# A change to a kernel

A Trainium2 kernel in Tile. Each change is traced through the code before it is run; then its result is given, and at the end why.

## The inputs

The reference program's inputs, by name, type and shape:

~~~text
x: float32 [4096, 512]
adj: float32 [4096, 4096]
L0_gnn_W: float32 [512, 512]
L0_gnn_b: float32 [512]
L0_gnn_src_proj: float32 [1, 8, 64]
L0_gnn_trg_proj: float32 [1, 8, 64]
L1_gnn_Wks: float32 [8, 512, 64]
L1_gnn_Wqs: float32 [8, 512, 64]
L1_gnn_Wvs: float32 [8, 512, 64]
L1_gnn_Wo: float32 [8, 64, 512]
~~~

## The kernel

This version passes the check below.

~~~python
from contextlib import ExitStack
import concourse.bass as bass
import concourse.tile as tile
from concourse import mybir
from concourse._compat import with_exitstack
from concourse.masks import make_identity
F32 = mybir.dt.float32
AF = mybir.ActivationFunctionType
ALU = mybir.AluOpType
AX = mybir.AxisListType
PSUM = bass.MemoryType.PSUM
DRAM = bass.MemoryType.DRAM
P = 128
EPS = 1e-5
SLOPE = 0.01
BIG = 1e16
FMAX = 3.4028234663852886e38
@with_exitstack
def kernel_body(
    ctx: ExitStack,
    tc: tile.TileContext,
    x: bass.AP,
    adj: bass.AP,
    w0: bass.AP,
    b0: bass.AP,
    src_proj: bass.AP,
    trg_proj: bass.AP,
    wks: bass.AP,
    wqs: bass.AP,
    wvs: bass.AP,
    wo: bass.AP,
    out: bass.AP,
):
    nc = tc.nc
    N, DM = x.shape
    H, D = src_proj.shape[1:]
    HD = H * D
    NB = N // P
    KC = DM // P
    HC = HD // P
    HG = H // 2
    GW = HG * D
    RPT = P // H
    assert DM == 512 and HD == 512 and N % 2048 == 0
    const = ctx.enter_context(tc.tile_pool(name="const", bufs=1))
    dram = ctx.enter_context(tc.tile_pool(name="dram", bufs=1, space=DRAM))
    ident = const.tile([P, P], F32, name="ident")
    make_identity(nc, ident)
    eps = const.tile([P, 1], F32, name="eps")
    nc.gpsimd.memset(eps, EPS)
    d1_d = dram.tile([P, NB, HD], F32, name="d1_d")
    trg_d = dram.tile([NB * H, P], F32, name="trg_d")
    x1_d = dram.tile([N, DM], F32, name="x1_d")
    q_d = dram.tile([P, HC, N], F32, name="q_d")
    def normed(pool, xt):
        stats = pool.tile([P, 6], F32, name="stats")
        nc.vector.bn_stats(stats, xt)
        mv = pool.tile([P, 2], F32, name="mv")
        nc.vector.bn_aggr(mv, stats)
        rstd = pool.tile([P, 1], F32, name="rstd")
        nc.scalar.activation(rstd, mv[:, 1:2], AF.Sqrt, bias=eps)
        nc.vector.reciprocal(rstd, rstd)
        hn = pool.tile([P, DM], F32, name="hn")
        nc.vector.tensor_scalar(hn, xt, mv[:, 0:1], rstd, ALU.subtract, ALU.mult)
        return hn
    l0 = ExitStack()
    keep = l0.enter_context(tc.tile_pool(name="l0keep", bufs=1))
    src = keep.tile([P, NB, H], F32, name="src")
    with tc.tile_pool(name="p0c", bufs=1) as pc, tc.tile_pool(name="p0", bufs=3) as pw, tc.tile_pool(
        name="p0t", bufs=3, space=PSUM
    ) as pst, tc.tile_pool(name="p0m", bufs=3, space=PSUM) as psm:
        wn = pc.tile([P, HC, DM], F32, name="wn")
        nc.sync.dma_start(wn, w0.rearrange("(c p) i -> p c i", p=P))
        bb = pc.tile([P, HD], F32, name="bb")
        nc.sync.dma_start(bb, b0.partition_broadcast(P))
        proj = pc.tile([P, 2, HD], F32, name="proj")
        nc.sync.dma_start(proj[:, 0, :], src_proj.rearrange("x h d -> (x h d)").partition_broadcast(P))
        nc.sync.dma_start(proj[:, 1, :], trg_proj.rearrange("x h d -> (x h d)").partition_broadcast(P))
        trg = pc.tile([P, NB, H], F32, name="trg")
        wt = pc.tile([P, KC, HD], F32, name="wt")
        for kc in range(KC):
            tp = pst.tile([P, 512], F32, tag="tp", name="wtp")
            for c in range(HC):
                nc.tensor.transpose(tp[:, bass.ts(c, P)], wn[:, c, bass.ts(kc, P)], ident)
            nc.vector.tensor_copy(wt[:, kc, :], tp)
        for rb in range(NB):
            xt = pw.tile([P, DM], F32, name="xt")
            nc.sync.dma_start(xt, x[bass.ts(rb, P), :])
            hn = normed(pw, xt)
            tp = pst.tile([P, 512], F32, tag="tp", name="htp")
            for kc in range(KC):
                nc.tensor.transpose(tp[:, bass.ts(kc, P)], hn[:, bass.ts(kc, P)], ident)
            hT = pw.tile([P, DM], F32, name="hT")
            nc.scalar.activation(hT, tp, AF.Relu)
            mp = psm.tile([P, HD], F32, name="mp")
            for kc in range(KC):
                nc.tensor.matmul(
                    mp, lhsT=hT[:, bass.ts(kc, P)], rhs=wt[:, kc, :],
                    start=(kc == 0), stop=(kc == KC - 1),
                )
            d1 = pw.tile([P, HD], F32, name="d1")
            nc.vector.tensor_add(d1, mp, bb)
            nc.sync.dma_start(d1_d[:, rb, :], d1)
            pr = pw.tile([P, 2, HD], F32, name="pr")
            for s in range(2):
                nc.gpsimd.tensor_mul(pr[:, s, :], d1, proj[:, s, :])
            for s, dst in ((0, src), (1, trg)):
                nc.vector.tensor_reduce(
                    dst[:, rb, :], pr[:, s, :].rearrange("p (h d) -> p h d", d=D), AX.X, ALU.add
                )
        trg_rows = trg.rearrange("p rb h -> p (rb h)")
        for k in range(NB // RPT):
            tp = pst.tile([P, 512], F32, tag="tp", name="ttp")
            nc.tensor.transpose(tp[:, :P], trg_rows[:, bass.ts(k, P)], ident)
            tt = pw.tile([P, P], F32, name="tt")
            nc.vector.tensor_copy(tt, tp[:, :P])
            nc.sync.dma_start(trg_d[bass.ts(k, P), :], tt)
    HALF = N // 2
    with tc.tile_pool(name="a0k", bufs=1) as pk, tc.tile_pool(name="a0a", bufs=4) as pa, tc.tile_pool(
        name="a0t", bufs=5
    ) as pt, tc.tile_pool(name="a0p", bufs=3) as pp, tc.tile_pool(name="a0s", bufs=3) as psb, tc.tile_pool(
        name="a0tr", bufs=3, space=PSUM
    ) as ptr, tc.tile_pool(name="a0o", bufs=2, space=PSUM) as po:
        def scores0(trg_b, adj_rows, src_col):
            ts_, nm2, sm2 = [], psb.tile([P, 2], F32, name="nm2"), psb.tile([P, 2], F32, name="sm2")
            for f in range(2):
                t = pt.tile([P, HALF], F32, name="t")
                nc.scalar.activation(t, trg_b[:, bass.ts(f, HALF)], AF.Identity, bias=src_col)
                nc.vector.scalar_tensor_tensor(t, t, SLOPE, t, ALU.mult, ALU.max)
                nc.vector.tensor_tensor_reduce(
                    out=t, in0=t, in1=adj_rows[f], scale=-1.0, scalar=FMAX,
                    op0=ALU.add, op1=ALU.min, accum_out=nm2[:, f : f + 1],
                )
                ts_.append(t)
            nm = psb.tile([P, 1], F32, name="nm")
            nc.vector.tensor_reduce(nm, nm2, AX.X, ALU.min)
            for f in range(2):
                nc.scalar.activation(
                    ts_[f], ts_[f], AF.Exp, bias=nm, scale=-1.0, accum_out=sm2[:, f : f + 1]
                )
            return ts_, sm2
        def gather0(g, rb, hh, xt, v, ts_, sm2):
            o = po.tile([P, D], F32, name="o")
            nq = N // 1024
            for q in range(nq):
                tr = ptr.tile([P, 1024], F32, name="tr")
                per = nq // 2
                for j in range(8):
                    nc.tensor.transpose(
                        tr[:, bass.ts(j, P)],
                        ts_[q // per][:, bass.ds((q % per) * 1024 + j * P, P)], ident,
                    )
                pT = pp.tile([P, 1024], F32, name="pT")
                if q % 4 == 3:
                    nc.vector.tensor_copy(pT, tr)
                else:
                    nc.scalar.copy(pT, tr)
                for j in range(8):
                    mb = q * 8 + j
                    nc.tensor.matmul(
                        o, lhsT=pT[:, bass.ts(j, P)], rhs=v[:, mb, bass.ts(hh, D)],
                        start=(mb == 0), stop=(mb == NB - 1),
                    )
            den = psb.tile([P, 1], F32, name="den")
            nc.vector.tensor_reduce(den, sm2, AX.X, ALU.add)
            nc.vector.reciprocal(den, den)
            cols = xt[:, bass.ts(hh, D)]
            nc.vector.scalar_tensor_tensor(cols, o, den, cols, ALU.mult, ALU.add)
            if hh == HG - 1:
                nc.sync.dma_start(x1_d[bass.ts(rb, P), bass.ts(g, GW)], xt)
        pending = None
        for g in range(2):
            trg_b = []
            v = pk.tile([P, NB, GW], F32, name="v")
            for hh in range(HG):
                tb = pk.tile([P, N], F32, tag=f"tb{hh}", name=f"tb{hh}")
                nc.sync.dma_start(
                    tb.rearrange("p (rb n) -> p rb n", n=P),
                    trg_d.rearrange("(rb h) n -> h rb n", h=H)[g * HG + hh].partition_broadcast(P),
                )
                trg_b.append(tb)
            nc.sync.dma_start(v, d1_d[:, :, bass.ts(g, GW)])
            for rb in range(NB):
                halves = []
                for f in range(2):
                    a = pa.tile([P, HALF], F32, name="a")
                    nc.sync.dma_start(a, adj[bass.ts(rb, P), bass.ts(f, HALF)])
                    halves.append(a)
                xt = psb.tile([P, GW], F32, name="xt")
                nc.sync.dma_start(xt, x[bass.ts(rb, P), bass.ts(g, GW)])
                for hh in range(HG):
                    ts_, sm2 = scores0(trg_b[hh], halves, src[:, rb, g * HG + hh : g * HG + hh + 1])
                    if pending is not None:
                        gather0(*pending)
                    pending = (g, rb, hh, xt, v, ts_, sm2)
        gather0(*pending)
    l0.close()
    k_d = dram.tile([P, HC, N], F32, name="k_d")
    v_d = dram.tile([P, NB, HD], F32, name="v_d")
    att_d = dram.tile([N, HD], F32, name="att_d")
    with tc.tile_pool(name="p2c", bufs=1) as pc, tc.tile_pool(name="p2", bufs=2) as pw, tc.tile_pool(
        name="p2b", bufs=2
    ) as pb, tc.tile_pool(name="p2t", bufs=3, space=PSUM) as pst, tc.tile_pool(
        name="p2m", bufs=4, space=PSUM
    ) as psm:
        ws = []
        for nm_, w in (("wk", wks), ("wq", wqs), ("wv", wvs)):
            wt = pc.tile([P, KC, HD], F32, name=nm_)
            for h in range(H):
                nc.scalar.dma_start(
                    wt[:, :, bass.ts(h, D)], w[h].rearrange("(kc p) d -> p kc d", p=P)
                )
            ws.append(wt)
        wk, wq, wv = ws
        for nb in range(N // 512):
            hT = pb.tile([P, KC, 512], F32, name="hT")
            for j in range(4):
                rb = nb * 4 + j
                xt = pw.tile([P, DM], F32, name="xt")
                nc.sync.dma_start(xt, x1_d[bass.ts(rb, P), :])
                hn = normed(pw, xt)
                tp = pst.tile([P, KC, P], F32, name="tp")
                for kc in range(KC):
                    nc.tensor.transpose(tp[:, kc, :], hn[:, bass.ts(kc, P)], ident)
                nc.scalar.activation(hT[:, :, bass.ts(j, P)], tp, AF.Relu)
            qs = pb.tile([P, HC, 512], F32, name="qs")
            ks = pb.tile([P, HC, 512], F32, name="ks")
            for c in range(HC):
                for w, kind in ((wk, 0), (wq, 1)):
                    mp = psm.tile([P, 512], F32, tag="mp", name="mp")
                    for kc in range(KC):
                        nc.tensor.matmul(
                            mp, lhsT=w[:, kc, bass.ts(c, P)], rhs=hT[:, kc, :],
                            start=(kc == 0), stop=(kc == KC - 1),
                        )
                    if kind == 0:
                        nc.vector.tensor_copy(ks[:, c, :], mp)
                    else:
                        nc.scalar.mul(qs[:, c, :], mp, -1.0 / D**0.5)
            nc.sync.dma_start(q_d[:, :, bass.ts(nb, 512)], qs)
            nc.sync.dma_start(k_d[:, :, bass.ts(nb, 512)], ks)
            vs = pb.tile([P, 4, HD], F32, name="vs")
            for j in range(4):
                mp = psm.tile([P, 512], F32, tag="mp", name="mpv")
                for kc in range(KC):
                    nc.tensor.matmul(
                        mp, lhsT=hT[:, kc, bass.ts(j, P)], rhs=wv[:, kc, :],
                        start=(kc == 0), stop=(kc == KC - 1),
                    )
                nc.vector.tensor_copy(vs[:, j, :], mp)
            nc.sync.dma_start(v_d[:, bass.ts(nb, 4), :], vs)
    CH = 1024
    NCH = N // CH
    GR = 2
    NG = NB // GR
    STEPS = GR * NCH
    MB = NB // STEPS
    LEAD = STEPS + 1
    PR = 2 * D
    with tc.tile_pool(name="a1w", bufs=1) as pk, tc.tile_pool(name="a1kv", bufs=NCH) as pkv, tc.tile_pool(
        name="a1a", bufs=9
    ) as pa, tc.tile_pool(name="a1t", bufs=24) as pt, tc.tile_pool(name="a1p", bufs=7) as pp, tc.tile_pool(
        name="a1q", bufs=3
    ) as pq, tc.tile_pool(name="a1x", bufs=1) as px, tc.tile_pool(name="a1s", bufs=12) as psb, tc.tile_pool(
        name="a1sc", bufs=3, space=PSUM
    ) as psc, tc.tile_pool(name="a1tr", bufs=4, space=PSUM) as ptr, tc.tile_pool(
        name="a1o", bufs=1, space=PSUM
    ) as po:
        wot = pk.tile([P, HC, DM], F32, name="wot")
        nc.scalar.dma_start(wot, wo.rearrange("h d o -> (h d) o").rearrange("(c p) o -> p c o", p=P))
        class Group:
            def __init__(self, c, g):
                self.c, self.g = c, g
                self.t = {}
                self.nm = {}
                self.pT = {}
        kv = {c: ([], []) for c in range(HC)}
        def load_keys(c, q):
            k = pkv.tile([P, CH], F32, name="kc")
            nc.sync.dma_start(k, k_d[:, c, bass.ts(q, CH)])
            kv[c][0].append(k)
        def load_values(c, q):
            v = pkv.tile([P, CH // P, PR], F32, name="vc")
            nc.sync.dma_start(v, v_d[:, bass.ts(q, CH // P), bass.ts(c, PR)])
            kv[c][1].append(v)
        def load_queries(G):
            G.q = pq.tile([P, GR * P], F32, name="q")
            nc.sync.dma_start(G.q, q_d[:, G.c, bass.ts(G.g, GR * P)])
        def penalty(G, r, q):
            rb = G.g * GR + r
            a = pa.tile([P, CH], F32, name="a")
            nc.sync.dma_start(a, adj[bass.ts(rb, P), bass.ts(q, CH)])
            if rb * P // CH == q:
                diag = a[:, bass.ds(rb * P - q * CH, P)]
                nc.gpsimd.tensor_scalar(diag, diag, 0.0, None, ALU.max)
                nc.vector.tensor_max(diag, diag, ident)
            nc.gpsimd.tensor_scalar(a, a, 0.0, -1.0, ALU.max, ALU.add)
            nc.gpsimd.tensor_scalar(a, a, -BIG, None, ALU.mult)
            return a
        def scores(G, r, q, half):
            if half == 0:
                G.t[r, q] = [pt.tile([P, CH], F32, name="t") for _ in range(2)]
                if q == 0:
                    G.nm[r] = [psb.tile([P, 2 * NCH], F32, name="nm8") for _ in range(2)]
            ks = kv[G.c][0]
            sc = [psc.tile([P, 512], F32, name="sc") for _ in range(2)]
            for h in range(2):
                nc.tensor.matmul(
                    sc[h],
                    lhsT=G.q[h * D : (h + 1) * D, bass.ts(r, P)],
                    rhs=ks[q][h * D : (h + 1) * D, bass.ts(half, 512)],
                    start=True, stop=True,
                )
            return sc
        def masked(G, r, q, half, sc, a):
            for h in range(2):
                cols = bass.ts(half, 512)
                nc.vector.tensor_tensor_reduce(
                    out=G.t[r, q][h][:, cols], in0=sc[h], in1=a[:, cols], scale=1.0, scalar=FMAX,
                    op0=ALU.add, op1=ALU.min, accum_out=G.nm[r][h][:, 2 * q + half : 2 * q + half + 1],
                )
        def smallest(G, r):
            for h in range(2):
                nm = psb.tile([P, 1], F32, name="nm")
                nc.vector.tensor_reduce(nm, G.nm[r][h], AX.X, ALU.min)
                G.nm[r, h] = nm
            if r == 0:
                G.sm = psb.tile([P, GR * 2, NCH], F32, name="sm")
        def exps(G, r, q):
            for h in range(2):
                t = G.t[r, q][h]
                nc.scalar.activation(
                    t, t, AF.Exp, bias=G.nm[r, h], scale=-1.0, accum_out=G.sm[:, r * 2 + h, q : q + 1]
                )
        def turned(G, i):
            trs = []
            for b in range(MB):
                mb = i * MB + b
                q, at = mb * P // CH, mb * P % CH
                tr = ptr.tile([P, 512], F32, tag="tr", name="tr")
                for h in range(2):
                    for r in range(GR):
                        nc.tensor.transpose(
                            tr[:, bass.ts(h * GR + r, P)], G.t[r, q][h][:, bass.ds(at, P)], ident
                        )
                trs.append(tr)
            return trs
        def taken(G, i, trs, b):
            pT = pp.tile([P, 512], F32, name="pT")
            if b == MB - 1:
                nc.vector.tensor_copy(pT, trs[b])
            else:
                nc.scalar.copy(pT, trs[b])
            G.pT[i, b] = pT
        def weighted(G, i):
            vs = kv[G.c][1]
            if i == 0:
                G.o = po.tile([P, GR * P], F32, name="o")
            for b in range(MB):
                mb = i * MB + b
                q, at = mb * P // CH, mb % (CH // P)
                pT = G.pT.pop((i, b))
                for h in range(2):
                    nc.tensor.matmul(
                        G.o[h * D : (h + 1) * D, :],
                        lhsT=vs[q][:, at, bass.ts(h, D)],
                        rhs=pT[:, bass.ts(h, GR * P)],
                        start=(mb == 0), stop=(mb == NB - 1),
                    )
        def finish(G):
            oT = px.tile([P, GR * P], F32, name="oT")
            nc.scalar.copy(oT, G.o)
            den = psb.tile([P, GR * 2], F32, name="den")
            nc.vector.tensor_reduce(den, G.sm, AX.X, ALU.add)
            nc.vector.reciprocal(den, den)
            back = ptr.tile([P, 512], F32, tag="tr", name="back")
            for r in range(GR):
                nc.tensor.transpose(back[:, bass.ts(r, P)], oT[:, bass.ts(r, P)], ident)
            att = px.tile([P, GR * 2, D], F32, name="att")
            nc.vector.tensor_mul(
                att, back[:, : GR * P].rearrange("p (u d) -> p u d", d=D),
                den.unsqueeze(2).to_broadcast([P, GR * 2, D]),
            )
            nc.sync.dma_start(
                att_d[bass.ts(G.g, GR * P), bass.ts(G.c, PR)].rearrange("(r p) d -> p r d", p=P),
                att.rearrange("p (r h) d -> p r (h d)", h=2),
            )
        def project(rb):
            xt = px.tile([P, DM], F32, name="xt")
            nc.sync.dma_start(xt, x1_d[bass.ts(rb, P), :])
            at = px.tile([P, HD], F32, name="at")
            nc.sync.dma_start(at, att_d[bass.ts(rb, P), :])
            tr = ptr.tile([P, 512], F32, tag="tr", name="atr")
            for c in range(HC):
                nc.tensor.transpose(tr[:, bass.ts(c, P)], at[:, bass.ts(c, P)], ident)
            aT = px.tile([P, HD], F32, name="aT")
            nc.scalar.copy(aT, tr)
            o = ptr.tile([P, 512], F32, tag="tr", name="oo")
            for c in range(HC):
                nc.tensor.matmul(
                    o, lhsT=aT[:, bass.ts(c, P)], rhs=wot[:, c, :], start=(c == 0), stop=(c == HC - 1)
                )
            nc.vector.tensor_add(xt, xt, o)
            nc.sync.dma_start(out[bass.ts(rb, P), :], xt)
        groups = [Group(c, g) for c in range(HC) for g in range(NG)]
        with tc.manual_schedule():
            pens = {}
            def prefetch(n):
                if n < len(groups) * STEPS:
                    G, k = groups[n // STEPS], n % STEPS
                    if k == 0:
                        load_queries(G)
                    pens[n] = penalty(G, k // NCH, k % NCH)
            AHEAD = 5
            for q in range(NCH):
                load_keys(0, q)
                load_values(0, q)
            for n in range(AHEAD):
                prefetch(n)
            for s in range(len(groups) * STEPS + LEAD + 1):
                prefetch(s + AHEAD)
                c, at = divmod(s + NCH - 1, NG * STEPS)
                if 0 < c < HC and at < NCH:
                    load_keys(c, at)
                c, at = divmod(s - LEAD - 1 + STEPS - 3, NG * STEPS)
                if 0 < c < HC and at < STEPS and at % 2 == 0:
                    load_values(c, at // 2)
                make = s < len(groups) * STEPS
                if make:
                    G, k = groups[s // STEPS], s % STEPS
                    r, q = k // NCH, k % NCH
                n = s - LEAD
                turn = 0 <= n < len(groups) * STEPS
                if turn:
                    T, i = groups[n // STEPS], n % STEPS
                    trs = turned(T, i)
                if make:
                    sc = scores(G, r, q, 0)
                if turn:
                    for b in range(MB):
                        taken(T, i, trs, b)
                if make:
                    masked(G, r, q, 0, sc, pens[s])
                if n >= 1:
                    W, w = groups[(n - 1) // STEPS], (n - 1) % STEPS
                    weighted(W, w)
                if make:
                    sc = scores(G, r, q, 1)
                    masked(G, r, q, 1, sc, pens.pop(s))
                    if q == NCH - 1:
                        smallest(G, r)
                e = s - NCH
                if 0 <= e < len(groups) * STEPS:
                    exps(groups[e // STEPS], e % STEPS // NCH, e % STEPS % NCH)
                if n >= 1 and w == STEPS - 1:
                    finish(W)
                    if W.c == HC - 1 and W.g > 0:
                        for r in range(GR):
                            project((W.g - 1) * GR + r)
            for r in range(GR):
                project((NG - 1) * GR + r)
_INS = [
    "x", "adj", "L0_gnn_W", "L0_gnn_b", "L0_gnn_src_proj", "L0_gnn_trg_proj",
    "L1_gnn_Wks", "L1_gnn_Wqs", "L1_gnn_Wvs", "L1_gnn_Wo",
]
def kernel(**inputs):
    import numpy as _np
    import concourse.bacc as _bacc
    import concourse.tile as _tile
    from concourse import mybir as _mybir
    from concourse.bass_utils import run_bass_kernel_spmd as _run
    nc = _bacc.Bacc("TRN2", target_bir_lowering=False, num_devices=1)
    arrays, args = {}, []
    for name in _INS:
        a = _np.ascontiguousarray(inputs[name])
        arrays[f"in_{name}_dram"] = a
        args.append(nc.dram_tensor(f"in_{name}_dram", a.shape, _mybir.dt.from_np(a.dtype), kind="ExternalInput").ap())
    shape = tuple(inputs["x"].shape)
    args.append(nc.dram_tensor("out_0_dram", shape, F32, kind="ExternalOutput").ap())
    with _tile.TileContext(nc) as tc:
        kernel_body(tc, *args)
    r = _run(nc, [arrays], core_ids=[0])
    return r.results[0]["out_0_dram"]
~~~

## The check

Each version is built for the chip and then run in the instruction-level simulator with its race detector on. The run must end, and the outputs must be finite and agree with the reference within bounds. A version can fail by a data race, a semaphore race, a deadlock, NaN or inf, wrong values, a read of memory that it has not written, or a refusal by the build. The simulator fills memory that was never written with NaN and refuses most reads of bytes that still belong to an earlier tile. Tile gives a tile its slot at its first write; tiles of one tag take their slots in the order in which the code first writes them, while other ready work may be reordered; a deadlock over slots is found when the kernel is built. The race detector takes semaphore waits and drains, with what follows from them, as order. Queue order serves between TensorE's matmuls and transposes, except in the row-tile case below; on another engine it does not order a compute instruction's write after an earlier compute instruction's read, whatever the distance. It also counts as data races, when nothing orders them, two engines on one PSUM bank and 32-partition quadrant, reads included; two matmuls from different row tiles of one tiling mode into one bank and quadrant; and two Pool instructions in which different Q7 cores both read or both write the same 16 partitions, the cores being counted from each operand's start partition. A wait on an engine's compute instruction covers its earlier compute instructions. Most reads of SBUF or PSUM bytes last written under another tensor's name are refused, padding included.

## Change 1, to the kernel above

~~~diff
--- before.py
+++ after.py
@@ -49,7 +49,7 @@
     eps = const.tile([P, 1], F32, name="eps")
     nc.gpsimd.memset(eps, EPS)
     d1_d = dram.tile([P, NB, HD], F32, name="d1_d")
-    trg_d = dram.tile([NB * H, P], F32, name="trg_d")
+    trg_d = dram.tile([H, N], F32, name="trg_d")
     x1_d = dram.tile([N, DM], F32, name="x1_d")
     q_d = dram.tile([P, HC, N], F32, name="q_d")
     def normed(pool, xt):
@@ -114,90 +114,181 @@
             nc.tensor.transpose(tp[:, :P], trg_rows[:, bass.ts(k, P)], ident)
             tt = pw.tile([P, P], F32, name="tt")
             nc.vector.tensor_copy(tt, tp[:, :P])
-            nc.sync.dma_start(trg_d[bass.ts(k, P), :], tt)
-    HALF = N // 2
-    with tc.tile_pool(name="a0k", bufs=1) as pk, tc.tile_pool(name="a0a", bufs=4) as pa, tc.tile_pool(
-        name="a0t", bufs=5
-    ) as pt, tc.tile_pool(name="a0p", bufs=3) as pp, tc.tile_pool(name="a0s", bufs=3) as psb, tc.tile_pool(
+            for j in range(RPT):
+                nc.sync.dma_start(trg_d[:, bass.ts(k * RPT + j, P)], tt[j * H : (j + 1) * H, :])
+    CH = 2048
+    NCH = N // CH
+    GR = 2
+    NG = NB // GR
+    PR = 2 * D
+    PAIRS = H // 2
+    STEPS = GR * 2 * NCH
+    MB = NB // STEPS
+    TW = 1024
+    LEAD = STEPS + 1
+    with tc.tile_pool(name="a0k", bufs=1) as pk, tc.tile_pool(name="a0v", bufs=4) as pv, tc.tile_pool(
+        name="a0a", bufs=3
+    ) as pa, tc.tile_pool(name="a0t", bufs=14) as pt, tc.tile_pool(name="a0p", bufs=4) as pp, tc.tile_pool(
+        name="a0x", bufs=1
+    ) as px, tc.tile_pool(name="a0s", bufs=4) as psb, tc.tile_pool(
         name="a0tr", bufs=3, space=PSUM
     ) as ptr, tc.tile_pool(name="a0o", bufs=2, space=PSUM) as po:
-        def scores0(trg_b, adj_rows, src_col):
-            ts_, nm2, sm2 = [], psb.tile([P, 2], F32, name="nm2"), psb.tile([P, 2], F32, name="sm2")
-            for f in range(2):
-                t = pt.tile([P, HALF], F32, name="t")
-                nc.scalar.activation(t, trg_b[:, bass.ts(f, HALF)], AF.Identity, bias=src_col)
-                nc.vector.scalar_tensor_tensor(t, t, SLOPE, t, ALU.mult, ALU.max)
-                nc.vector.tensor_tensor_reduce(
-                    out=t, in0=t, in1=adj_rows[f], scale=-1.0, scalar=FMAX,
-                    op0=ALU.add, op1=ALU.min, accum_out=nm2[:, f : f + 1],
-                )
-                ts_.append(t)
-            nm = psb.tile([P, 1], F32, name="nm")
-            nc.vector.tensor_reduce(nm, nm2, AX.X, ALU.min)
-            for f in range(2):
-                nc.scalar.activation(
-                    ts_[f], ts_[f], AF.Exp, bias=nm, scale=-1.0, accum_out=sm2[:, f : f + 1]
-                )
-            return ts_, sm2
-        def gather0(g, rb, hh, xt, v, ts_, sm2):
-            o = po.tile([P, D], F32, name="o")
-            nq = N // 1024
-            for q in range(nq):
-                tr = ptr.tile([P, 1024], F32, name="tr")
-                per = nq // 2
-                for j in range(8):
-                    nc.tensor.transpose(
-                        tr[:, bass.ts(j, P)],
-                        ts_[q // per][:, bass.ds((q % per) * 1024 + j * P, P)], ident,
-                    )
-                pT = pp.tile([P, 1024], F32, name="pT")
-                if q % 4 == 3:
+        class Group:
+            def __init__(self, c, g):
+                self.c, self.g = c, g
+                self.t = {}
+                self.nm = {}
+                self.pT = {}
+        feats = {c: [] for c in range(PAIRS)}
+        targets = {}
+        rows_of_adj = {}
+        def load_targets(c):
+            targets[c] = []
+            for h in range(2):
+                tb = pk.tile([P, N], F32, tag=f"tb{h}", name=f"tb{h}")
+                nc.sync.dma_start(tb, trg_d[2 * c + h].partition_broadcast(P))
+                targets[c].append(tb)
+        def load_feats(c, q):
+            per = NB // 4
+            v = pv.tile([P, per, PR], F32, name="v")
+            nc.sync.dma_start(v, d1_d[:, bass.ts(q, per), bass.ts(c, PR)])
+            feats[c].append(v)
+        def load_adj(G, r, f):
+            a = pa.tile([P, CH], F32, name="a")
+            nc.sync.dma_start(a, adj[bass.ts(G.g * GR + r, P), bass.ts(f, CH)])
+            rows_of_adj[G, r, f] = a
+        def leaky(G, r, h, f):
+            t = pt.tile([P, CH], F32, name="t")
+            rb = G.g * GR + r
+            nc.scalar.activation(
+                t, targets[G.c][h][:, bass.ts(f, CH)], AF.Prelu,
+                bias=src[:, rb, 2 * G.c + h : 2 * G.c + h + 1], alpha=SLOPE,
+            )
+            G.t[r, h, f] = t
+        def masked(G, r, h, f):
+            t = G.t[r, h, f]
+            if f == 0:
+                G.nm[r, h] = psb.tile([P, NCH + 1], F32, name="nm2")
+            nm = G.nm[r, h]
+            nc.vector.tensor_tensor_reduce(
+                out=t, in0=t, in1=rows_of_adj[G, r, f], scale=-1.0, scalar=FMAX,
+                op0=ALU.add, op1=ALU.min, accum_out=nm[:, f : f + 1],
+            )
+            if f == NCH - 1:
+                nc.vector.tensor_reduce(nm[:, NCH : NCH + 1], nm[:, :NCH], AX.X, ALU.min)
+            if (r, h, f) == (0, 0, 0):
+                G.sm = psb.tile([P, GR * 2, NCH], F32, name="sm")
+        def exps(G, r, h, f):
+            t = G.t[r, h, f]
+            u = r * 2 + h
+            nc.scalar.activation(
+                t, t, AF.Exp, bias=G.nm[r, h][:, NCH : NCH + 1], scale=-1.0,
+                accum_out=G.sm[:, u, f : f + 1],
+            )
+        def turned(G, i):
+            trs = []
+            for b in range(MB):
+                mb = i * MB + b
+                f, at = mb * P // CH, mb * P % CH
+                if b % 2 == 0:
+                    tr = ptr.tile([P, TW], F32, name="tr")
+                    trs.append(tr)
+                for h in range(2):
+                    for r in range(GR):
+                        nc.tensor.transpose(
+                            tr[:, bass.ts(b % 2 * 4 + h * GR + r, P)], G.t[r, h, f][:, bass.ds(at, P)], ident
+                        )
+            return trs
+        def taken(G, i, trs):
+            for j, tr in enumerate(trs):
+                pT = pp.tile([P, TW], F32, name="pT")
+                if j == 1 and i % 3 == 1:
+                    nc.scalar.copy(pT, tr)
+                else:
                     nc.vector.tensor_copy(pT, tr)
-                else:
-                    nc.scalar.copy(pT, tr)
-                for j in range(8):
-                    mb = q * 8 + j
+                G.pT[i, j] = pT
+        def weighted(G, i):
+            if i == 0:
+                G.o = po.tile([P, GR * P], F32, name="o")
+            for b in range(MB):
+                mb = i * MB + b
+                pT = G.pT[i, b // 2]
+                for h in range(2):
                     nc.tensor.matmul(
-                        o, lhsT=pT[:, bass.ts(j, P)], rhs=v[:, mb, bass.ts(hh, D)],
+                        G.o[h * D : (h + 1) * D, :],
+                        lhsT=feats[G.c][mb // (NB // 4)][:, mb % (NB // 4), bass.ts(h, D)],
+                        rhs=pT[:, bass.ts(b % 2 * 2 + h, GR * P)],
                         start=(mb == 0), stop=(mb == NB - 1),
                     )
-            den = psb.tile([P, 1], F32, name="den")
-            nc.vector.tensor_reduce(den, sm2, AX.X, ALU.add)
+        def finish(G):
+            rows, cols = bass.ts(G.g, GR * P), bass.ts(G.c, PR)
+            xt = px.tile([P, GR, PR], F32, name="xt")
+            nc.sync.dma_start(xt, x[rows, cols].rearrange("(r p) d -> p r d", p=P))
+            oT = px.tile([P, GR * P], F32, name="oT")
+            nc.vector.tensor_copy(oT, G.o)
+            den = psb.tile([P, GR * 2], F32, name="den")
+            nc.vector.tensor_reduce(den, G.sm, AX.X, ALU.add)
             nc.vector.reciprocal(den, den)
-            cols = xt[:, bass.ts(hh, D)]
-            nc.vector.scalar_tensor_tensor(cols, o, den, cols, ALU.mult, ALU.add)
-            if hh == HG - 1:
-                nc.sync.dma_start(x1_d[bass.ts(rb, P), bass.ts(g, GW)], xt)
-        pending = None
-        for g in range(2):
-            trg_b = []
-            v = pk.tile([P, NB, GW], F32, name="v")
-            for hh in range(HG):
-                tb = pk.tile([P, N], F32, tag=f"tb{hh}", name=f"tb{hh}")
-                nc.sync.dma_start(
-                    tb.rearrange("p (rb n) -> p rb n", n=P),
-                    trg_d.rearrange("(rb h) n -> h rb n", h=H)[g * HG + hh].partition_broadcast(P),
-                )
-                trg_b.append(tb)
-            nc.sync.dma_start(v, d1_d[:, :, bass.ts(g, GW)])
-            for rb in range(NB):
-                halves = []
-                for f in range(2):
-                    a = pa.tile([P, HALF], F32, name="a")
-                    nc.sync.dma_start(a, adj[bass.ts(rb, P), bass.ts(f, HALF)])
-                    halves.append(a)
-                xt = psb.tile([P, GW], F32, name="xt")
-                nc.sync.dma_start(xt, x[bass.ts(rb, P), bass.ts(g, GW)])
-                for hh in range(HG):
-                    ts_, sm2 = scores0(trg_b[hh], halves, src[:, rb, g * HG + hh : g * HG + hh + 1])
-                    if pending is not None:
-                        gather0(*pending)
-                    pending = (g, rb, hh, xt, v, ts_, sm2)
-        gather0(*pending)
+            back = ptr.tile([P, TW], F32, tag="tr", name="back")
+            for r in range(GR):
+                nc.tensor.transpose(back[:, bass.ts(r, P)], oT[:, bass.ts(r, P)], ident)
+            att = px.tile([P, GR * 2, D], F32, name="att")
+            nc.vector.tensor_mul(
+                att, back[:, : GR * P].rearrange("p (u d) -> p u d", d=D),
+                den.unsqueeze(2).to_broadcast([P, GR * 2, D]),
+            )
+            nc.gpsimd.tensor_add(xt, xt, att.rearrange("p (r h) d -> p r (h d)", h=2))
+            nc.sync.dma_start(x1_d[rows, cols].rearrange("(r p) d -> p r d", p=P), xt)
+        groups = [Group(c, g) for c in range(PAIRS) for g in range(NG)]
+        total = len(groups) * STEPS
+        def step(n):
+            k = n % STEPS
+            return groups[n // STEPS], k // (2 * NCH), k // NCH % 2, k % NCH
+        with tc.manual_schedule():
+            load_targets(0)
+            for q in range(4):
+                load_feats(0, q)
+            AHEAD = 3
+            for n in range(AHEAD):
+                G, r, h, f = step(n)
+                if h == 0:
+                    load_adj(G, r, f)
+            leaky(*step(0))
+            for s in range(total + LEAD + 1):
+                n = s + AHEAD
+                if n < total:
+                    G, r, h, f = step(n)
+                    if h == 0:
+                        load_adj(G, r, f)
+                c, at = divmod(s + 1, NG * STEPS)
+                if 0 < c < PAIRS and at == 0:
+                    load_targets(c)
+                c, at = divmod(s - LEAD - 1 + STEPS - 3, NG * STEPS)
+                if 0 < c < PAIRS and at < STEPS and at % 2 == 0:
+                    load_feats(c, at // 2)
+                n = s - LEAD
+                turn = 0 <= n < total
+                if turn:
+                    T, i = groups[n // STEPS], n % STEPS
+                    trs = turned(T, i)
+                if 0 <= s - 2 < total:
+                    exps(*step(s - 2))
+                if s < total:
+                    masked(*step(s))
+                if s + 1 < total:
+                    leaky(*step(s + 1))
+                if turn:
+                    taken(T, i, trs)
+                if n >= 1:
+                    W, w = groups[(n - 1) // STEPS], (n - 1) % STEPS
+                    weighted(W, w)
+                    if w == STEPS - 1:
+                        finish(W)
     l0.close()
     k_d = dram.tile([P, HC, N], F32, name="k_d")
     v_d = dram.tile([P, NB, HD], F32, name="v_d")
     att_d = dram.tile([N, HD], F32, name="att_d")
+    pen_d = dram.tile([N, N], F32, name="pen_d")
     with tc.tile_pool(name="p2c", bufs=1) as pc, tc.tile_pool(name="p2", bufs=2) as pw, tc.tile_pool(
         name="p2b", bufs=2
     ) as pb, tc.tile_pool(name="p2t", bufs=3, space=PSUM) as pst, tc.tile_pool(
@@ -261,7 +352,7 @@
         name="a1a", bufs=9
     ) as pa, tc.tile_pool(name="a1t", bufs=24) as pt, tc.tile_pool(name="a1p", bufs=7) as pp, tc.tile_pool(
         name="a1q", bufs=3
-    ) as pq, tc.tile_pool(name="a1x", bufs=1) as px, tc.tile_pool(name="a1s", bufs=12) as psb, tc.tile_pool(
+    ) as pq, tc.tile_pool(name="a1x", bufs=1) as px, tc.tile_pool(name="a1j", bufs=2) as pj, tc.tile_pool(name="a1s", bufs=12) as psb, tc.tile_pool(
         name="a1sc", bufs=3, space=PSUM
     ) as psc, tc.tile_pool(name="a1tr", bufs=4, space=PSUM) as ptr, tc.tile_pool(
         name="a1o", bufs=1, space=PSUM
@@ -288,15 +379,21 @@
             nc.sync.dma_start(G.q, q_d[:, G.c, bass.ts(G.g, GR * P)])
         def penalty(G, r, q):
             rb = G.g * GR + r
+            rows, cols = bass.ts(rb, P), bass.ts(q, CH)
             a = pa.tile([P, CH], F32, name="a")
-            nc.sync.dma_start(a, adj[bass.ts(rb, P), bass.ts(q, CH)])
+            if G.c > 0:
+                nc.sync.dma_start(a, pen_d[rows, cols])
+                return a
+            nc.sync.dma_start(a, adj[rows, cols])
             if rb * P // CH == q:
                 diag = a[:, bass.ds(rb * P - q * CH, P)]
-                nc.gpsimd.tensor_scalar(diag, diag, 0.0, None, ALU.max)
                 nc.vector.tensor_max(diag, diag, ident)
-            nc.gpsimd.tensor_scalar(a, a, 0.0, -1.0, ALU.max, ALU.add)
-            nc.gpsimd.tensor_scalar(a, a, -BIG, None, ALU.mult)
+            nc.gpsimd.tensor_scalar(a, a, 0.0, None, ALU.max)
+            nc.gpsimd.tensor_scalar(a, a, -1.0, -BIG, ALU.add, ALU.mult)
             return a
+        def keep_penalty(G, r, q, a):
+            if G.c == 0:
+                nc.sync.dma_start(pen_d[bass.ts(G.g * GR + r, P), bass.ts(q, CH)], a)
         def scores(G, r, q, half):
             if half == 0:
                 G.t[r, q] = [pt.tile([P, CH], F32, name="t") for _ in range(2)]
@@ -385,16 +482,19 @@
                 att_d[bass.ts(G.g, GR * P), bass.ts(G.c, PR)].rearrange("(r p) d -> p r d", p=P),
                 att.rearrange("p (r h) d -> p r (h d)", h=2),
             )
-        def project(rb):
-            xt = px.tile([P, DM], F32, name="xt")
+        def fetched(rb):
+            xt = pj.tile([P, DM], F32, name="xt")
             nc.sync.dma_start(xt, x1_d[bass.ts(rb, P), :])
-            at = px.tile([P, HD], F32, name="at")
+            at = pj.tile([P, HD], F32, name="at")
             nc.sync.dma_start(at, att_d[bass.ts(rb, P), :])
+            return xt, at
+        def projection(rb, xt, at):
             tr = ptr.tile([P, 512], F32, tag="tr", name="atr")
             for c in range(HC):
                 nc.tensor.transpose(tr[:, bass.ts(c, P)], at[:, bass.ts(c, P)], ident)
             aT = px.tile([P, HD], F32, name="aT")
             nc.scalar.copy(aT, tr)
+            yield
             o = ptr.tile([P, 512], F32, tag="tr", name="oo")
             for c in range(HC):
                 nc.tensor.matmul(
@@ -402,9 +502,19 @@
                 )
             nc.vector.tensor_add(xt, xt, o)
             nc.sync.dma_start(out[bass.ts(rb, P), :], xt)
+        def projections(G):
+            yield
+            rows = [fetched(G.g * GR + r) for r in range(GR)]
+            yield
+            yield
+            for r in range(GR):
+                for _ in projection(G.g * GR + r, *rows[r]):
+                    yield
+                yield
         groups = [Group(c, g) for c in range(HC) for g in range(NG)]
         with tc.manual_schedule():
             pens = {}
+            after = iter(())
             def prefetch(n):
                 if n < len(groups) * STEPS:
                     G, k = groups[n // STEPS], n % STEPS
@@ -419,6 +529,8 @@
                 prefetch(n)
             for s in range(len(groups) * STEPS + LEAD + 1):
                 prefetch(s + AHEAD)
+                if s < len(groups) * STEPS:
+                    keep_penalty(groups[s // STEPS], s % STEPS // NCH, s % NCH, pens[s])
                 c, at = divmod(s + NCH - 1, NG * STEPS)
                 if 0 < c < HC and at < NCH:
                     load_keys(c, at)
@@ -434,6 +546,7 @@
                 if turn:
                     T, i = groups[n // STEPS], n % STEPS
                     trs = turned(T, i)
+                next(after, None)
                 if make:
                     sc = scores(G, r, q, 0)
                 if turn:
@@ -454,11 +567,10 @@
                     exps(groups[e // STEPS], e % STEPS // NCH, e % STEPS % NCH)
                 if n >= 1 and w == STEPS - 1:
                     finish(W)
-                    if W.c == HC - 1 and W.g > 0:
-                        for r in range(GR):
-                            project((W.g - 1) * GR + r)
-            for r in range(GR):
-                project((NG - 1) * GR + r)
+                    if W.c == HC - 1:
+                        after = projections(W)
+            for _ in after:
+                pass
 _INS = [
     "x", "adj", "L0_gnn_W", "L0_gnn_b", "L0_gnn_src_proj", "L0_gnn_trg_proj",
     "L1_gnn_Wks", "L1_gnn_Wqs", "L1_gnn_Wvs", "L1_gnn_Wo",
~~~

### Trace

1. The diff, in order.
- `trg_d` becomes `[H, N]`, and `tt` is stored by RPT small DMAs per k.
- Layer 0 is rewritten: pools a0k, a0v(4), a0a(3), a0t(14), a0p(4), a0x(1), a0s(4), PSUM a0tr(3) and a0o(2). `AF.Prelu` replaces Identity plus max, and the loop sits in `manual_schedule`.
- `pen_d [N, N]` is added, with `keep_penalty` writing it for c == 0 and `penalty` reading it for c > 0. The Pool arithmetic is regrouped.
- Pool a1j(2) is added. `project` becomes `fetched`, `projection` and `projections`, advanced by `next(after, None)` between `turned` and `scores`.

2. Constants. `nm8` holds `2 * NCH` columns, which suggests N = 4096, NB = 32, H = 8, D = 64. Layer 0 then has CH = 2048, NCH = 2, NG = 16, STEPS = 8, MB = 4, LEAD = 9, total = 512.

3. Layer 0 space per partition: ident and eps 544, src 1024, tb 32768, v 16384, a 24576, t 14*8192 = 114688, pT 16384, a0x 3072, a0s about 384. The sum is 209824, against about 208 KiB, so it fits by about 3 KiB. Layer 1 was about 204192; a0x-like `px` drops 4096 and `pj` adds 8192, giving 208288. PSUM in layer 0 is 3*2 + 2*1 = 8 banks.

4. Does `trg_d` receive the right rows? `tt` partition j*8+h holds rb = k*16+j, head h. The DMA writes `trg_d[:, ts(k*16+j, P)]` from partitions j*8 to j*8+7. With k = 0, 1 and j = 0..15 all 32 column blocks are written before `load_targets(0)`.

5. Tiles `t`. Step n is written by `leaky` at iteration n-1. In group base b, f=0 tiles are last read by `turned` i=3 at b+12, and f=1 tiles at b+16. At iteration b+15 the tiles b..b+16 exist, 17 less 4 freed, so 13 of 14 slots are live. A ring would need tile b+1 back at iteration b+14. The passing layer 1 would also break a ring: its pair written at b+15 would want the pair from b+3, freed at b+16. Slots therefore come from a free pool, and 14 suffice.

6. Is exp taken before its minimum? `exps(k)` runs at k+2, `masked(k+1)` at k+1, and the column `nm[:, NCH]` is reduced at f=1. For k = 6 this is b+8 after b+7. `turned(0)` at b+9 needs f=0 only, whose last exp is at b+8; f=1 is needed at b+13 and ready at b+9.

7. `a` with three slots: loads for steps 0 and 1 come first, step 4's at s=1, step 5's at s=2. The last waits for `masked(2)`, written later on VectorE. That needs only adjacency already loaded, so the sync queue merely waits. At s=5 a slot is free; at s=6 the load waits for `masked(6)` likewise.

8. `tr` and pT. `turned` fills positions `b % 2 * 4 + h*GR + r`, all 8, so the full copy reads written data. `weighted` takes 256 columns at index `b % 2 * 2 + h`, which matches. pT holds two per step; `taken(n)` replaces those of n-2, already read. The matmuls use K = 128, so one row tile; outputs at partitions 0 and 64 have separate quadrants, so each start flag clears only its own bits, as the Trainium skill's page "PSUM — Partial Sum Buffer" states.

9. Switching pairs. `load_targets(c)` at s = 128c-1 follows the last old `leaky` at 128c-2. `load_feats` quarter q at 128c+5+2q follows its last old use at 128c+3+2q and precedes first use at 128c+10+2q. Each falls clear of the older readers.

10. `finish` of layer 0: `back` uses the third tr slot or waits for `taken`. The Pool add has only SBUF operands. Head order u = r*2+h agrees in `sm`, `den` and `att`. `G.sm` has at most three live groups in four slots. Prelu takes a pointer bias and an alpha; the skill page "ScalarE activation tables" says Prelu picks its slope per side, so 0.01 on negatives equals the old max.

11. Penalty. Diagonal max with ident and then max with 0 gives the old value; (a-1)*(-BIG) is unchanged. `pen_d` at step n is written at s=n for c=0 and first read by `prefetch` at s=n+123, under the same name, with Tile tracking the dependency.

12. Generator count. Calls 1 to 3 only wait or fetch; call 4 does r0 transposes and the copy, call 5 its matmuls, call 6 and 7 r1. Seven calls fit the eight between finishes, and the last group is drained by `for _ in after`.

13. Can call 4 deadlock? At that point `turned` holds all 4 `tr` slots. `atr` needs one freed by `taken`, whose b=0..2 copies run on ScalarE and are written after `nc.scalar.copy(aT, tr)`. Under strict per-engine program order, aT's copy waits for atr, atr for a tr slot, and the slot for a copy behind aT's. The b=3 VectorE copy cannot go first, since pT tiles keep their order. This is a real cycle if the order is rigid.

14. What holds the order? The stated rule fixes only first writes within a tag and lets other ready work move. `taken` b=0 is ready: its tr is written and pT has 3 free slots (7 less 4). It can precede the unready aT copy; atr still follows the trs in its tag. The passing code already needs the fourth pT to wait on `weighted` written later (8 wanted, 7 slots), so the manual order is at least not global. Whether it is rigid per engine is not in the printed lines. Call 5 puts its add on VectorE and leaves ScalarE free, so it has no such cycle.

15. Forecast: data flow, space and indices close everywhere. The riskiest new access is atr's slot in call 4. The rule that ready work may be reordered closes it, with a deadlock at build the remaining doubt. A pass is the likelier result.

Verdict before the run: it passes the check (chance of passing: 62 in 100).

### Result

The version deadlocked.

~~~text
DeadlockException: Deadlock detected!
Tile atr_45369 (needed by I-45370, InstMatmult from kernel.py::494) is waiting for a slot of tag 'tr' of pool 'a1tr' (bufs=4); all of that tag's slots are held by tr_45349, tr_45354, tr_45359, tr_45364.
If the tiles on a line above must be live at the same time, raise bufs= for their tag or give some of them another tag.
  line 592, in kernel: with _tile.TileContext(nc) as tc:
~~~

## Trying a fix

Step 13 found this fault: the stuck `atr_45369` is call 4's tile, and the four holders `tr_45349`, `tr_45354`, `tr_45359` and `tr_45364` are the `turned` tiles filling `a1tr` (bufs=4). The repair must advance the generator while no turned tile awaits a later `taken`.

~~~diff
--- before.py
+++ after.py
@@ -543,9 +543,9 @@
                     r, q = k // NCH, k % NCH
                 n = s - LEAD
+                next(after, None)
                 turn = 0 <= n < len(groups) * STEPS
                 if turn:
                     T, i = groups[n // STEPS], n % STEPS
                     trs = turned(T, i)
-                next(after, None)
                 if make:
                     sc = scores(G, r, q, 0)
~~~

Before `turned`, every older `tr` tile already has its copy written, so `atr` gets a slot from earlier work. The fourth turned tile then waits at most for the aT copy or the add on `oo`, both written before it. Pools and totals stay unchanged, and seven working calls still fit between finishes. The remaining risk is a race or wrong value elsewhere in the rewritten layers, which the build failure kept from running. Chance of passing: 84 in 100.

The patched version stopped with an error in the simulator.

~~~text
NotImplementedError: the simulator doesn't model ACTIVATE function Prelu
~~~

### A second try, on top of the first

The first try's cause held: the build now gets past the slot deadlock and the simulator starts, so another fault that it hid now shows. The message says that the simulator does not model the ACTIVATE function Prelu. The only printed use is in `leaky`, where change 1 put `AF.Prelu` with `alpha=SLOPE` in place of `AF.Identity` and a VectorE `scalar_tensor_tensor`. The function and its slope may be sound on the chip, but the run cannot end with it. A repair can compute max(SLOPE * z, z), with z the target row plus the `src` bias, from functions the passing kernel already ran. Restoring that pair inside `leaky` does so for every step and leaves the new grouping, the stores and the schedule alone; no other line uses Prelu.

~~~diff
--- before.py
+++ after.py
@@ -162,7 +162,8 @@
             rb = G.g * GR + r
             nc.scalar.activation(
-                t, targets[G.c][h][:, bass.ts(f, CH)], AF.Prelu,
-                bias=src[:, rb, 2 * G.c + h : 2 * G.c + h + 1], alpha=SLOPE,
+                t, targets[G.c][h][:, bass.ts(f, CH)], AF.Identity,
+                bias=src[:, rb, 2 * G.c + h : 2 * G.c + h + 1],
             )
+            nc.vector.scalar_tensor_tensor(t, t, SLOPE, t, ALU.mult, ALU.max)
             G.t[r, h, f] = t
         def masked(G, r, h, f):
~~~

Identity with a pointer bias and the in-place max both ran in the passing kernel. The added VectorE instruction comes after `masked(s)` and before `taken`, and it waits only for an activation written before it, whose `t` slot is freed by older transposes, so no slot cycle appears. No tile is added. What remains is a wrong value or a race in the new layers, since the simulator stopped before comparing anything. Chance of passing: 85 in 100.

The patched version passed the check.

The run confirms both moves together: the build completes, and the outputs agree with the reference. It does not test the Prelu hunk alone, and the patched version was not run on a chip. Moving `next(after, None)` removes the slot cycle. The first try's "must" was too strict: copying aT on VectorE would also break that cycle, since the first `taken` copy on ScalarE would no longer stand behind it. The Prelu hunk only avoids a function that the simulator lacks; no run shows a fault of Prelu itself. It gives up one part of the change, the single activation in `leaky`: each step again needs a VectorE instruction. No other printed line needs mending.

## Why change 1 failed

The deciding rule is that inside `tc.manual_schedule()` each engine keeps the written order. The code points to it by the name, and the message confirms it, since the first three `taken` copies were otherwise ready. The passing kernel also drew `atr` and `oo` from `tr`, but called `project` only after `taken`, at the end of the trip or after the loop.

The second fault has its own rule: every function of an activation must be one that the simulator models, and the passing kernel used none that it lacks.

On a chip. The build stops while the instructions are being ordered, so no program exists and nothing reaches a chip.

The trace in hindsight. Step 13 traced the exact cycle. Step 14 then released it with "It can precede the unready aT copy", applying the general freedom to reorder ready work inside a block opened by `with tc.manual_schedule():`. That the freedom holds there was assumed.

The same step had half of the evidence. Four pT of the previous step plus four new ones make 8 against 7 slots, so the b = 3 copy needs `weighted`, written later, and the order cannot be one global list. That wait crosses from VectorE to TensorE, so it fits an order kept per engine and says nothing for moving two ScalarE copies past each other. No place in the passing loop asks for such a move: every `atr`, `oo` and `back` is opened after the `taken` copies of its trip.

Step 15's "The rule that ready work may be reordered closes it" repeats the error. Step 13's cycle should have stood as the finding. The slot and space counts of steps 3, 5 and 7 and the call count of step 12 hold on recount.

Step 10 judged Prelu by what ScalarE computes and did not ask whether the simulator models it. That is a separate question, since the check runs there, and step 15 named only a deadlock at build as the remaining doubt. The patched version passed with Identity and the old max.

To carry over. When a change moves a tile request inside `tc.manual_schedule()`, count the slots of its tag already held there. Where none is left, check that a copy which frees one does not stand, on its own engine, behind an instruction that waits, directly or through others, for the new tile. Do not let ready work overtake on one engine in such a block. Treat a function new to the kernel as a risk of its own for the check, even where the chip has it.
